# A change to a kernel

A Trainium2 kernel in raw Bass. Each change is traced through the code before it is run; then its result is given, and at the end why.

## The inputs

From the reference program:

~~~python
kernel_name = 'mk_xattn_ffn_d1_seqx_r8_3e4707'
~~~

The reference program's inputs, by name, type and shape:

~~~text
x: float32 [32, 64, 512]
ctx_4096: float32 [32, 64, 512]
pos_BxS2: int32 [32, 64]
mask_BxSxS2_ik0: int32 [32, 64, 64]
L0_xattn_Wq: float32 [512, 4096]
L0_xattn_Wk: float32 [512, 1024]
L0_xattn_Wv: float32 [512, 1024]
L0_xattn_Wo: float32 [4096, 512]
L0_ffn_weight: float32 [512, 512]
L0_ffn_bias: float32 [512]
L0_ffn_gate_w: float32 [8, 512]
L0_ffn_in_channel_scale: float32 [8, 512]
L0_ffn_out_channel_scale: float32 [8, 512]
~~~

## The kernel

This version passes the check below. Parts that the changes do not touch are left out, as marked.

~~~python
import concourse.bass as bass
from concourse import mybir
from contextlib import ExitStack
F32 = mybir.dt.float32
F32R = mybir.dt.float32r
I32 = mybir.dt.int32
ALU = mybir.AluOpType
ACT = mybir.ActivationFunctionType
AX = mybir.AxisListType
def attention_ffn(nc, x, ctx_in, pos, mask, wq, wk, wv, wo, ffn_w, ffn_bias, gate_w, in_scale, out_scale,
                  rope, out):
    B, S, E = x.shape
    D = 128
    H, KVH = wq.shape[1] // D, wk.shape[1] // D
    HG = H // KVH
    NE = gate_w.shape[0]
    MAXPOS = rope.shape[0]
    P = 128
    EC = E // P
    QT = 4
    TILES = B * S // P
    PAIRS = TILES // QT
    BT = PAIRS * P
    SLOTS = QT * KVH
    KQ = 1 + HG
    PROJ = KQ + 1
    CH = PROJ + HG
# ... lines 28 to 30 left out
    DUOS = PAIRS // 2
# ... lines 32 to 36 left out
    assert CH == 2 * RING and PROJ % WRING == 0 and BT == 512 and 2 * S == P and KVH == TJ + PAIRS + 2
    x_t = x.rearrange("(n b) s e -> n (b s) e", b=2)
# ... lines 39 to 44 left out
    stack = ExitStack()
    with stack:
        def sb(name, shape, dt=F32):
            return stack.enter_context(nc.sbuf_tensor(name, shape, dt))
        def sem(name):
            return stack.enter_context(nc.semaphore(name))
        xT_hi, xT_lo = (sb(n, [P, EC, 2 * BT], F32R) for n in ("xT_hi", "xT_lo"))
        cT_hi, cT_lo = (sb(n, [P, EC, 2 * BT], F32R) for n in ("cT_hi", "cT_lo"))
        acc = sb("acc", [P, 2 * PAIRS, E])
        cosT, sinT = sb("cosT", [P, 2 * BT]), sb("sinT", [P, 2 * BT])
        w_hi, w_lo = (sb(n, [P, WRING, EC, P], F32R) for n in ("w_hi", "w_lo"))
        wo_hi, wo_lo = (sb(n, [P, HG, E], F32R) for n in ("wo_hi", "wo_lo"))
        raw = sb("raw", [P, RING, E])
        qT = sb("qT", [P, HG // 2, 2 * BT])
        kT = sb("kT", [P, BT])
        vT = sb("vT", [P, BT])
        v_hi, v_lo = (sb(n, [P, PAIRS, D], F32R) for n in ("v_hi", "v_lo"))
        oT_hi, oT_lo = (sb(n, [P, PAIRS, HG, P], F32R) for n in ("oT_hi", "oT_lo"))
# ... lines 63 to 75 stand in the diff
        pos_one, pos_first = sb("pos_one", [P, 1], I32), sb("pos_first", [P, PAIRS], I32)
        s_stat, s_mv = sb("s_stat", [P, PAIRS, 6]), sb("s_mv", [P, PAIRS, 2])
        s_var, s_rstd = sb("s_var", [P, PAIRS]), sb("s_rstd", [P, PAIRS])
        half = sb("half", [P, PAIRS])
        x_stat, f_stat = sb("x_stat", [P, 6]), sb("f_stat", [P, 6])
        x_mv, f_mv = sb("x_mv", [P, 2]), sb("f_mv", [P, 2])
# ... lines 82 to 84 left out
        sgnT = sb("sgnT", [P, EC, E], F32R)
        in_sc, out_sc = sb("in_sc", [P, E], F32R), sb("out_sc", [P, E], F32R)
        route, routeT = sb("route", [P, P]), sb("routeT", [P, P], F32R)
        rexp = sb("rexp", [P, NE])
        rmax, rsum, rrec = sb("rmax", [P, 1]), sb("rsum", [P, 1]), sb("rrec", [P, 1])
        bias_b = sb("bias_b", [P, E])
        y = sb("y", [P, E])
        xs_hi, xs_lo = sb("xs_hi", [P, E], F32R), sb("xs_lo", [P, E], F32R)
        four_tiles = qT[:, :, :].rearrange("p a (b n) -> p (a b) n", n=E)
# ... lines 94 to 106 stand in the diff
                self.bank, self.tile, self.tile_T = bank, tile, tile_T
                self.route, self.routeT, self.rexp = route, routeT, rexp
                self.rmax, self.rsum, self.rrec = rmax, rsum, rrec
                self.xs_hi, self.xs_lo, self.y = xs_hi, xs_lo, y
        in_slot = FfnBuffers(f_stat[:, :], f_mv[:, :], f_var[:, :], f_rstd[:, :], aux[:, :], f_tile[:, :], fT[:, :], route[:, :], routeT[:, :], rexp[:, :],
                             rmax[:, :], rsum[:, :], rrec[:, :], xs_hi[:, :], xs_lo[:, :], y[:, :])
        at_end = [FfnBuffers(s_stat[:, p, :], s_mv[:, p, :], s_var[:, p:p + 1], s_rstd[:, p:p + 1],
                             [aux, sc_ps, tr_ps, o_ps[0]][p][:, :], raw[:, p, :], four_tiles[:, p, :],
                             swp[:, 0, bass.ts(p, P)], cT_hi[:, p, 0:P], rows[:, 32 * p:32 * p + NE],
                             rows[:, P + 4 * p:P + 4 * p + 1], rows[:, P + 4 * p + 1:P + 4 * p + 2],
                             rows[:, P + 4 * p + 2:P + 4 * p + 3],
                             xT_hi[:, p, E:2 * E], xT_lo[:, p, E:2 * E],
                             (cosT if p < 2 else sinT)[:, bass.ts(p % 2, E)]) for p in range(PAIRS)]
        assert QT % 2 == 0
        last_wo_hi, last_wo_lo = xT_hi[:, :, 0:E], xT_lo[:, :, 0:E]
# ... lines 122 to 124 left out
        x_in, c_in, rows_in, mask_in, res_in = (sem(n) for n in ("x_in", "c_in", "rows_in", "mask_in", "res_in"))
# ... lines 126 to 138 left out
        probs_tr, pT_h, pT_l = sem("probs_tr"), sem("pT_h"), sem("pT_l")
        pv_done, o_hi, o_lo, added, fill_ok = (sem(n) for n in ("pv_done", "o_hi", "o_lo", "added", "fill_ok"))
        pos_ok, rows_tr, rope_ok = sem("pos_ok"), sem("rows_tr"), sem("rope_ok")
        x_st1, x_st2, x_st3, x_st4, xn_ok = (sem(n) for n in ("x_st1", "x_st2", "x_st3", "x_st4", "xn_ok"))
        x_tr, x_hi, x_lo, c_tr, c_hi, c_lo = (sem(n) for n in ("x_tr", "x_hi", "x_lo", "c_tr", "c_hi", "c_lo"))
        f_st1, f_st2, f_st3, f_st4, fn_ok = (sem(n) for n in ("f_st1", "f_st2", "f_st3", "f_st4", "fn_ok"))
        fn_tr, fn_T, lg_done, rm_ok, re_ok, rr_ok = (sem(n) for n in ("fn_tr", "fn_T", "lg_done", "rm_ok", "re_ok", "rr_ok"))
        rt_ok, rt_tr, rt_hi, rt_lo = (sem(n) for n in ("rt_ok", "rt_tr", "rt_hi", "rt_lo"))
        isc_done, xs_ok, xs_h, xs_l, osc_done, osc_ok = (sem(n) for n in ("isc_done", "xs_ok", "xs_h", "xs_l", "osc_done", "osc_ok"))
        f_done, biased, y_mul, y_ok = (sem(n) for n in ("f_done", "biased", "y_mul", "y_ok"))
        LAST_STEPS, PRODUCT_STEP = 10, 6
        block = stack.enter_context(nc.Block())
        class Slot:
            def __init__(self, q, g, ffn, intake, residual=False):
                self.q, self.g = q, g
                self.U = q * KVH + g
                n = self.U if isinstance(self.U, int) else None
                self.number = n
                self.proj = n is None or n < SLOTS
                self.attn = n is None or 1 <= n <= SLOTS
                self.wo = n is None or n >= 2
                self.first_attn, self.first_proj = n == 1, n == 0
# ... lines 161 to 166 stand in the diff
                self.new_mask = isinstance(g, int) and g == 0 and (n is None or 0 < n < SLOTS)
        last_attention = Slot(QT, 0, False, False)
        def last_tile(p):
            return TILES - PAIRS + p, PAIRS + p, at_end[p]
        def run_slots(eng, slot, last_step, newest_first=False):
# ... lines 172 to 185 left out
        def quarter(eng, slot, q, has_ffn, has_intake):
            first = isinstance(q, int) and q == 0
# ... lines 188 to 195 left out
        def jobs_of(s):
            i = s.g - TJ
            t = tile_in(s, i if s.residual else s.g if isinstance(s.g, int) else s.g - PAIRS) if s.intake else None
            f = ((s.q - 1) * PAIRS + i, (1 - s.side) * PAIRS + i) if s.ffn else None
            return t, f, tile_in(s, i) if s.residual else None
        def loads_of(s):
            return FIRST_STREAM if s.first_proj else STREAM if s.proj else [PROJ + h for h in range(HG)]
        def ring_use(s, n):
            return (n % RING, n // RING + 1) if s.first_proj else ((n - HG) % RING, 2 * s.U + (n - HG) // RING + 1)
        def split_count(s, n):
            return n + 1 if s.first_proj else s.U * CH - HG + n + 1
# ... lines 207 to 210 left out
        def one(tile):
            return slice(tile, tile + 1) if isinstance(tile, int) else bass.ds(tile, 1)
        def span(start, n):
            return slice(start, start + n) if isinstance(start, int) else bass.ds(start, n)
        def row(buffer, tile):
            return buffer[:, one(tile), :].rearrange("p a n -> p (a n)")
        def row_of(dram, t):
            return dram[bass.ds(t, 1)].rearrange("a p n -> (a p) n")
        def by_chunk(bank):
            return bank[:, :].rearrange("p (c n) -> p c n", n=P)
# ... lines 221 to 227 stand in the diff
            h = j - 1
            dst = qT[:, h // 2, :].rearrange("p (b a s) -> p b a s", a=2, s=S)[:, :, h % 2, :]
            return dst, lambda ap: ap.rearrange("p (b s) -> p b s", s=S)
        def flat2(buffer):
            return buffer[:, :, :].rearrange("p b n -> p (b n)")
        def wait_alone(eng, semaphore, count):
            eng.wait_ge(semaphore, count)
# ... lines 235 to 247 stand in the diff
                    else:
                        grp = s.g
                    if not (s.first_proj and n < RING):
                        sp.wait_ge(wsplit_lo, split_count(s, n) - RING)
                    if c < PROJ:
                        src = (wk_c[:, :, bass.ts(grp, D)] if c == 0 else
                               wv_c[:, :, bass.ts(grp, D)] if c == PROJ - 1 else
                               wq_c[:, :, bass.ts(grp * HG + (c - 1), D)])
                        sp.dma_start(raw[:, r, :].rearrange("p (c n) -> p c n", n=P), src).then_inc(raw_in[r], 16)
                    else:
                        sp.dma_start(raw[:, r, :], wo[bass.ts(grp * HG + (c - PROJ), D), :]).then_inc(raw_in[r], 16)
                    if s.first_proj and n == 0:
                        for p in range(2):
                            sp.dma_start(acc[:, p, :], row_of(x_t, p)).then_inc(x_first_in[p], 16)
                if s.first_proj:
                    load_constants()
            def load_mask(q):
                for h in range(2):
                    sp.dma_start(msk[h * S:(h + 1) * S, :, :].rearrange("s n (b t) -> s n b t", b=2),
                                 mask_t[bass.ds(q * PAIRS, PAIRS)].rearrange("n s b t -> s n b t")).then_inc(mask_in, 16)
            def load_constants():
                sp.dma_start(fw, ffn_w.rearrange("(c p) n -> p c n", p=P)).then_inc(fw_in, 16)
                load_mask(0)
                sp.wait_ge(zeros_ok, 4)
                sp.dma_start(gate_raw[0:NE, :], gate_w).then_inc(gate_in, 16)
                for k in range(3):
                    sp.dma_start(in_raw[32 * k:32 * k + NE, :], in_scale).then_inc(sc_in, 16)
                    sp.dma_start(out_raw[32 * k:32 * k + NE, :], out_scale).then_inc(sc_in, 16)
# ... lines 276 to 282 stand in the diff
                    sp.wait_ge(gate_tr, 1)
                if s.new_mask:
                    sp.wait_ge(masked, s.U * DUOS)
                    load_mask(s.q)
                if s.number == SLOTS:
                    for h in range(HG):
                        r, _ = ring_use(s, h)
                        sp.wait_ge(wsplit_lo, split_count(s, h) - RING)
                        sp.dma_start(raw[:, r, :], wo[bass.ts((KVH - 1) * HG + h, D), :]).then_inc(raw_in[r], 16)
            for p in range(2):
                sp.dma_start(c_first[:, p, :], row_of(ctx_t, p)).then_inc(c_first_in[p], 16)
            run_slots(sp, slot, lambda s, step, p: None)
        @block.gpsimd
        def _(pool):
            def gather_rows(dst, positions):
                return nc.gpsimd.indirect_dma_start(dst, None, rope, bass.IndirectOffsetOnAxis(ap=positions, axis=0))
# ... lines 299 to 305 left out
            def split_lo(s, n):
                c, (r, _) = loads_of(s)[n], ring_use(s, n)
                pool.wait_ge(wsplit_hi, split_count(s, n))
                if c < PROJ:
                    hi, lo = (flat(w[:, rank(s, c) % WRING, :, :]) for w in (w_hi, w_lo))
                else:
                    hi, lo = (wo_hi, wo_lo) if s.proj else (last_wo_hi, last_wo_lo)
                    hi, lo = hi[:, c - PROJ, :], lo[:, c - PROJ, :]
                nc.gpsimd.tensor_tensor(lo, raw[:, r, :], hi.bitcast(F32), ALU.subtract).then_inc(wsplit_lo, 1)
            def rope_sum(s, j):
                pool.wait_ge(sin_done, s.U * KQ + j + 1)
                pool.wait_ge(cos_done, s.U * KQ + j + 1)
                dst, by_batch = rope_out(j)
                nc.gpsimd.tensor_tensor(dst, dst, by_batch(swp[:, j % 2, :]), ALU.add).then_inc(roped, 1)
# ... lines 320 to 331 left out
            def xs_lo_split(f, b):
                pool.wait_ge(xs_h, f + 1)
                nc.gpsimd.tensor_tensor(b.xs_lo, b.tile_T, b.xs_hi.bitcast(F32), ALU.subtract).then_inc(xs_l, 1)
            def add_residual(f, place, b):
                wait_alone(pool, y_mul, f + 1)
                nc.gpsimd.tensor_tensor(b.y, b.y, row(acc, place), ALU.add).then_inc(y_ok, 1)
            def first_projections(s):
                second = Slot(0, 1, False, False)
                for n in range(3, PROJ):
                    split_lo(s, n)
                    rope_sum(s, n - 3)
                split_lo(second, 0)
                rope_sum(s, KQ - 2)
                split_lo(second, 1)
                rope_sum(s, KQ - 1)
            def slot(s):
                t, f, residual = jobs_of(s)
                if s.first_proj:
                    return first_projections(s)
                if s.intake:
                    gather(t[0])
                    x_root(t[0])
                if s.ffn:
                    f_root(f[0], in_slot)
                if s.proj:
                    for n in range(2 if s.first_attn else 0, 3):
                        split_lo(s, n)
                if s.ffn:
                    add_bias(*f)
                if s.proj:
                    split_lo(s, 3)
                    split_lo(s, 4)
                    rope_sum(s, 0)
                    rope_sum(s, 1)
# ... lines 366 to 378 stand in the diff
                if s.number == 1:
                    pool.wait_ge(bias_in, 16)
                if s.new_mask:
                    wait_alone(pool, exped, s.U * DUOS)
                    nc.gpsimd.memset(scores[:, :, :], MASKED).then_inc(fill_ok, 1)
                if s.number == SLOTS:
                    for n in range(HG):
                        split_lo(s, n)
            def last_step(s, step, p):
                f, place, b = last_tile(p)
                if step == 0 and p == 0:
                    wait_alone(pool, roped, SLOTS * KQ)
                    nc.gpsimd.memset(swp[:, 0, :], 0.0).then_inc(route_ok, 1)
# ... lines 392 to 397 left out
                if step == 5:
                    xs_lo_split(f, b)
# ... lines 400 to 419 left out
        def _(act):
            def copy(dst, src):
                return nc.scalar.activation(dst, src, ACT.Copy)
            def scaled(dst, src):
                return nc.scalar.activation(dst, src, ACT.Copy, scale=ROOT_SCALE)
            def split_hi(s, n):
                c, (r, use) = loads_of(s)[n], ring_use(s, n)
                act.wait_ge(raw_in[r], 16 * use)
                if c < PROJ:
                    k = rank(s, c)
                    if not (s.first_proj and k < WRING):
                        act.wait_ge(proj_done, s.U * PROJ + k - WRING + 1)
                    hi = flat(w_hi[:, k % WRING, :, :])
                elif s.proj:
                    if s.wo:
                        act.wait_ge(outproj_done, (s.U - 1) * PAIRS)
                    hi = wo_hi[:, c - PROJ, :]
                else:
                    hi = last_wo_hi[:, c - PROJ, :]
                copy(hi, raw[:, r, :]).then_inc(wsplit_hi, 1)
            def v_in_rows(s):
                act.wait_ge(v_tr, s.U)
                if not s.first_attn:
                    act.wait_ge(pv_done, (s.U - 1) * DUOS)
                copy(flat2(v_hi), V_BANK[:, :]).then_inc(v_h, 1)
            def exp_duo(s, d, part=range(8)):
# ... lines 446 to 452 stand in the diff
                if 7 in part:
                    last.then_inc(exped, 1)
# ... lines 455 to 463 stand in the diff
                    act.wait_ge(outproj_done, (s.U - 2) * PAIRS + p + 1)
                copy(oT_hi[:, p, :, :].rearrange("p h (b s) -> p b h s", b=2), heads_of_o(p)).then_inc(o_hi, 1)
            def v_out(s):
                act.wait_ge(proj_done, s.U * PROJ + rank(s, PROJ - 1) + 1)
                if not s.first_proj:
                    act.wait_ge(v_tr, s.U)
                copy(vT[:, :], proj_bank(s, PROJ - 1)[:, :]).then_inc(vT_ok, 1)
            def c_split(t, place):
                act.wait_ge(c_tr, t + 1)
                copy(cT_hi[:, :, span(place * P, P)], by_chunk(aux)).then_inc(c_hi, 1)
# ... lines 474 to 477 left out
            def x_split(t, place):
                act.wait_ge(x_tr, t + 1)
                copy(xT_hi[:, :, span(place * P, P)], by_chunk(aux)).then_inc(x_hi, 1)
            def f_transposed(f, b):
                act.wait_ge(fn_tr, f + 1)
                copy(b.tile_T, b.bank).then_inc(fn_T, 1)
# ... lines 484 to 486 left out
            def route_hi(f, b):
                act.wait_ge(rt_tr, f + 1)
                copy(b.routeT, b.bank[:, 0:P]).then_inc(rt_hi, 1)
            def xs_split(f, b):
                act.wait_ge(xs_ok, f + 1)
                copy(b.xs_hi, b.tile_T).then_inc(xs_h, 1)
            def out_scales(f, b):
                act.wait_ge(osc_done, f + 1)
                if b is in_slot:
                    act.wait_ge(out_done, 16 * (f + 1))
                copy(b.y, b.bank).then_inc(osc_ok, 1)
            def store(f, b):
                act.wait_ge(y_ok, f + 1)
                nc.scalar.dma_start(row_of(out_t, f), b.y).then_inc(out_done, 16)
            def load_residual(t, place):
                nc.scalar.dma_start(row(acc, place), row_of(x_t, t)).then_inc(res_in, 16)
            def attend_last(s):
                for n in range(HG):
                    split_hi(s, n)
# ... lines 506 to 508 left out
                pT_hi_split(s, 0)
                exp_duo(s, 1, range(4, 8))
                out_hi(s, 0)
                out_hi(s, 1)
                pT_hi_split(s, 1)
            def first_attention(s):
                ffn_constants()
                split_hi(s, 2)
                v_in_rows(s)
                split_hi(s, 3)
                exp_duo(s, 0)
                split_hi(s, 4)
                split_hi(s, 5)
                exp_duo(s, 1)
                split_hi(s, 6)
# ... lines 524 to 536 stand in the diff
                split_hi(s, 4)
                act.wait_ge(fw_in, 16)
                for c in range(EC):
                    nc.scalar.activation(fw[:, c, :], fw[:, c, :], ACT.Sign).then_inc(fw_sgn, 1)
                split_hi(s, 5)
                act.wait_ge(sc_in, 16 * 6)
                copy(in_sc[:, :], in_raw[:, :]).then_inc(sc_hi, 1)
                copy(out_sc[:, :], out_raw[:, :]).then_inc(sc_hi, 1)
                second = Slot(0, 1, False, False)
                split_hi(second, 0)
                split_hi(second, 1)
            def slot(s):
                t, f, residual = jobs_of(s)
# ... lines 550 to 553 left out
                if s.first_attn:
                    return first_attention(s)
                if s.proj:
                    split_hi(s, 0)
                    split_hi(s, 1)
                if s.attn:
                    v_in_rows(s)
                if s.proj:
                    split_hi(s, 2)
                if s.intake:
                    c_split(*t)
                if s.ffn:
                    f_transposed(f[0], in_slot)
                if s.attn:
# ... lines 568 to 573 stand in the diff
                if s.ffn:
                    router_exp(f[0], in_slot)
                if s.proj:
# ... lines 577 to 601 stand in the diff
                if s.residual:
                    load_residual(*residual)
            def last_step(s, step, p):
                f, _, b = last_tile(p)
                if step == 0 and p == 1:
                    out_hi(last_attention, 2)
                    out_hi(last_attention, 3)
                piece = [None, f_transposed, router_exp, route_hi, xs_split, out_scales, None, None, None, store][step]
                if piece:
                    piece(f, b)
            def ffn_constants():
                act.wait_ge(gate_tr, 1)
                copy(gateT[:, :, :], by_chunk(GATE_BANK)[:, :, 0:NE]).then_inc(gate_ok, 1)
                for c in range(EC):
                    act.wait_ge(fw_tr, c + 1)
                    copy(sgnT[:, c, :], SGN_BANK[c][:, :]).then_inc(fw_ok, 1)
            def first_quarter():
                for p in range(PAIRS):
                    act.wait_ge(c_tr, p + 1)
                    copy(cT_hi[:, :, bass.ts(p, P)], by_chunk(C_BANK[p])).then_inc(c_hi, 1)
                    if p == 1:
                        split_hi(first_slot, 0)
                split_hi(first_slot, 1)
                split_hi(first_slot, 2)
                for p in range(PAIRS):
                    act.wait_ge(x_tr, p + 1)
                    copy(xT_hi[:, :, bass.ts(p, P)], by_chunk(X_BANK[p])).then_inc(x_hi, 1)
                for i in range(PAIRS // 2):
                    act.wait_ge(rows_tr, 2 * i + 2)
                    scaled(cosT[:, bass.ts(i, 2 * P)], ROWS_BANK[i][:, 0:2 * P])
                    scaled(sinT[:, bass.ts(i, 2 * P)], ROWS_BANK[i][:, 2 * P:4 * P]).then_inc(rope_ok, 2)
            nc.scalar.dma_start(pos_i[:, :], pos.rearrange("(n b) s -> (b s) n", b=2),
                                allow_slow_non_contiguous=True).then_inc(pos_in, 16)
            for p in (2, 3):
                nc.scalar.dma_start(c_first[:, p, :], row_of(ctx_t, p)).then_inc(c_first_in[p], 16)
            for p in (2, 3):
                nc.scalar.dma_start(acc[:, p, :], row_of(x_t, p)).then_inc(x_first_in[p], 16)
# ... lines 639 to 644 left out
        def _(dve):
            def lo_of(dst, src, hi):
                return nc.vector.tensor_tensor(dst, src, hi.bitcast(F32), ALU.subtract)
# ... lines 648 to 651 left out
            def soft_a(s, d):
                n = (s.U - 1) * DUOS + d
                if d == 0 and isinstance(s.g, int) and s.g == 1:
# ... lines 655 to 658 left out
                nc.vector.copy_predicated(
                    sc.rearrange("p i (a n) -> p i a n", a=2),
                    msk[:, 2 * d:2 * d + 2, :].unsqueeze(2).to_broadcast([P, 2, 2, P]),
                    DUO_BANK[d][:, :].rearrange("p (i a n) -> p i a n", i=2, a=2)).then_inc(masked, 1)
                dve.wait_ge(masked, n + 1)
                nc.vector.tensor_reduce(neg_max[:, d, :], sc.rearrange("p i (a t) -> p (i a) t", t=S),
                                        AX.X, ALU.max, negate=True).then_inc(maxed, 1)
            def soft_b(s, d):
                n = (s.U - 1) * DUOS + d
                e = probs[:, d, :].rearrange("p (k t) -> p k t", t=S)
                dve.wait_ge(exped, n + 1)
                nc.vector.reciprocal(srec[:, d, :], ssum[:, d, :]).then_inc(recd, 1)
                dve.wait_ge(recd, n + 1)
                nc.vector.tensor_tensor(e, e, srec[:, d, :].unsqueeze(2).to_broadcast([P, 8, S]),
                                        ALU.mult).then_inc(probs_ok, 1)
            def v_lo_split(s):
                dve.wait_ge(v_h, s.U)
# ... lines 676 to 682 stand in the diff
                      oT_hi[:, p, :, :].rearrange("p h (b s) -> p b h s", b=2)).then_inc(o_lo, 1)
            def rotate(s, j):
                k = j % 2
                here = span(s.side * BT, BT)
                dst, by_batch = rope_out(j)
                if s.attn and j == 0:
                    dve.wait_ge(scores_done, s.U * DUOS)
                bank = proj_bank(s, j)
                dve.wait_ge(proj_done, s.U * PROJ + rank(s, j) + 1)
                if s.first_proj:
                    dve.wait_ge(rope_ok, PAIRS)
                if j >= 2:
                    dve.wait_ge(roped, s.U * KQ + j - 1)
                elif not s.first_proj:
                    dve.wait_ge(roped, s.U * KQ - j)
                for to, of in ((slice(0, D // 2), slice(D // 2, D)), (slice(D // 2, D), slice(0, D // 2))):
                    last = nc.vector.tensor_tensor(swp[to, k, :], bank[of, :], sinT[to, here], ALU.mult)
                last.then_inc(sin_done, 1)
                nc.vector.tensor_tensor(dst, by_batch(bank[:, :]), by_batch(cosT[:, here]), ALU.mult).then_inc(cos_done, 1)
# ... lines 702 to 710 left out
            def x_stats(t):
                dve.wait_ge(x_in, 16 * (t - PAIRS + 1))
                tile_stats(x_tile[:, :], x_stat[:, :], x_mv[:, :], x_var[:, :], x_st1, x_st2, x_st3, t)
            def x_norm(t):
                dve.wait_ge(x_st4, t + 1)
                nc.vector.tensor_scalar(x_tile[:, :], x_tile[:, :], x_mv[:, 0:1], x_rstd[:, :],
                                        ALU.subtract, ALU.mult).then_inc(xn_ok, 1)
            def c_lo_split(t, place):
                dve.wait_ge(c_hi, t + 1)
                lo_of(cT_lo[:, :, span(place * P, P)], by_chunk(aux), cT_hi[:, :, span(place * P, P)]).then_inc(c_lo, 1)
            def x_lo_split(t, place):
                dve.wait_ge(x_hi, t + 1)
                lo_of(xT_lo[:, :, span(place * P, P)], by_chunk(aux), xT_hi[:, :, span(place * P, P)]).then_inc(x_lo, 1)
# ... lines 724 to 729 left out
            def router_max(f, b):
                dve.wait_ge(lg_done, f + 1)
                nc.vector.tensor_reduce(b.rmax, b.bank[:, 0:NE], AX.X, ALU.max, negate=True).then_inc(rm_ok, 1)
# ... lines 733 to 739 left out
            def route_lo(f, b):
                dve.wait_ge(rt_hi, f + 1)
                lo_of(b.routeT[64:96, :], b.bank[64:96, 0:P], b.routeT[64:96, :]).then_inc(rt_lo, 1)
            def scale_in(f, b):
                dve.wait_ge(isc_done, f + 1)
                nc.vector.tensor_tensor(b.tile_T, b.bank, b.tile_T, ALU.mult).then_inc(xs_ok, 1)
            def finish(f, b):
                dve.wait_ge(f_done, f + 1)
                dve.wait_ge(osc_ok, f + 1)
                nc.vector.tensor_tensor(b.y, b.bank, b.y, ALU.mult).then_inc(y_mul, 1)
            def attend_last(s):
# ... lines 751 to 757 left out
                pT_lo_split(s, 0)
# ... lines 759 to 762 left out
                pT_lo_split(s, 1)
            def first_attention(s):
                v_lo_split(s)
                soft_a(s, 0)
                soft_a(s, 1)
                rotate(s, 0)
                rotate(s, 1)
                soft_b(s, 0)
# ... lines 771 to 778 stand in the diff
                out_lo(s, 2)
                out_lo(s, 3)
            def slot(s):
                t, f, residual = jobs_of(s)
                if s.number == SLOTS:
                    return attend_last(s)
                if s.first_attn:
                    return first_attention(s)
                if s.intake:
                    pick_positions(t[0])
                    x_stats(t[0])
                if s.ffn:
                    dve.wait_ge(added, s.q * KVH * PAIRS)
                    f_stats(*f, in_slot)
                    f_norm(*f, in_slot)
                if s.wo:
                    add_out(s, 0)
                if s.attn:
# ... lines 797 to 799 left out
                if s.intake:
# ... lines 801 to 803 left out
                    add_out(s, 1)
                if s.attn:
                    soft_b(s, 0)
                if s.wo:
                    add_out(s, 2)
# ... lines 809 to 846 stand in the diff
                    wait_alone(dve, res_in, 16 * PAIRS * s.q)
            def last_step(s, step, p):
                f, place, b = last_tile(p)
                if step == 0:
                    add_out(s, p)
# ... lines 852 to 858 left out
                if step == 2:
                    router_max(f, b)
# ... lines 861 to 863 left out
                if step == 4:
                    scale_in(f, b)
# ... lines 866 to 878 left out
            def first_quarter():
# ... lines 880 to 883 left out
                for p in range(PAIRS):
                    dve.wait_ge(c_hi, p + 1)
                    here = bass.ts(p, P)
                    lo_of(cT_lo[:, :, here], by_chunk(C_BANK[p]), cT_hi[:, :, here]).then_inc(c_lo, 1)
# ... lines 888 to 897 left out
                for p in range(PAIRS):
                    nc.vector.tensor_scalar(x_first[p][:, :], acc[:, p, :], s_mv[:, p, 0:1], s_rstd[:, p:p + 1],
                                            ALU.subtract, ALU.mult).then_inc(xn_ok, 1)
                for p in range(PAIRS):
                    dve.wait_ge(x_hi, p + 1)
                    here = bass.ts(p, P)
                    lo_of(xT_lo[:, :, here], by_chunk(X_BANK[p]), xT_hi[:, :, here]).then_inc(x_lo, 1)
            def scales_lo():
                dve.wait_ge(sc_hi, 2)
                lo_of(in_sc[32:64, :], in_raw[32:64, :], in_sc[32:64, :]).then_inc(sc_lo, 1)
                lo_of(out_sc[32:64, :], out_raw[32:64, :], out_sc[32:64, :]).then_inc(sc_lo, 1)
# ... lines 909 to 911 left out
        def _(pe):
            def transpose(dst, src):
                return nc.tensor.transpose(dst, src, ident[:, :])
            def transpose_tile(bank, src):
                for c in range(EC):
                    last = transpose(bank[:, bass.ts(c, P)], src[:, bass.ts(c, P)])
                return last
            def split_products(bank, operands):
                last, n = None, len(operands)
                for i, (a_hi, a_lo, b_hi, b_lo) in enumerate(operands):
                    nc.tensor.matmul(bank, a_hi, b_hi, start=i == 0, stop=False)
                    nc.tensor.matmul(bank, a_hi, b_lo, start=False, stop=False)
                    last = nc.tensor.matmul(bank, a_lo, b_hi, start=False, stop=i == n - 1)
                return last
            def out_proj(s, p):
# ... lines 927 to 939 left out
                pe.wait_ge(o_lo, n + 1)
                hi, lo = (last_wo_hi, last_wo_lo) if s.after_last else (wo_hi, wo_lo)
                split_products(chunk[OUT_BANK[p]][:, :],
                               [(oT_hi[:, p, h, :], oT_lo[:, p, h, :], hi[:, h, :], lo[:, h, :])
                                for h in range(HG)]).then_inc(outproj_done, 1)
            def v_rows(s):
                pe.wait_ge(vT_ok, s.U)
                if not s.first_attn:
                    pe.wait_ge(o_lo, (s.U - 1) * PAIRS)
                for p in range(PAIRS):
                    last = transpose(V_BANK[:, bass.ts(p, D)], vT[:, bass.ts(p, P)])
                last.then_inc(v_tr, 1)
            def scores_of(s, d):
                n = (s.U - 1) * DUOS + d
                pe.wait_ge(roped, s.U * KQ)
                if not s.first_attn:
                    pe.wait_ge(pT_l, n - DUOS + 1)
                for p in (2 * d, 2 * d + 1):
                    for hp in range(HG // 2):
                        for b in range(2):
                            at, place = 2 * p + b, 4 * (p % 2) + 2 * hp + b
                            for a in range(2):
                                queries = slice(at * P + a * S, at * P + (a + 1) * S)
                                last = nc.tensor.matmul(DUO_BANK[d][a * S:(a + 1) * S, bass.ts(place, S)],
                                                        qT[:, hp, queries], kT[:, bass.ts(at, S)], start=True, stop=True)
                last.then_inc(scores_done, 1)
            def probs_T(s, d):
                n = (s.U - 1) * DUOS + d
                pe.wait_ge(probs_ok, n + 1)
                for k in range(4):
                    last = transpose(DUO_BANK[d][:, bass.ts(k, P)], probs[:, d, bass.ts(k, P)])
                last.then_inc(probs_tr, 1)
            def values(s, d):
                n = (s.U - 1) * DUOS + d
                pe.wait_ge(pT_l, n + 1)
                if d == 0:
# ... lines 976 to 988 stand in the diff
                if s.first_proj:
                    if j < 2:
                        pe.wait_ge(c_lo if j == 0 else x_lo, PAIRS)
                    elif j == 2:
                        pe.wait_ge(vT_ok, 1)
# ... lines 994 to 1012 left out
            def t_context(t):
                pe.wait_ge(c_in, 16 * (t - PAIRS + 1))
                transpose_tile(aux, c_tile).then_inc(c_tr, 1)
# ... lines 1016 to 1019 left out
            def t_x(t):
                pe.wait_ge(c_lo, t + 1)
                pe.wait_ge(xn_ok, t + 1)
                transpose_tile(aux, x_tile).then_inc(x_tr, 1)
            def t_f(f, b):
                pe.wait_ge(fn_ok, f + 1)
                transpose_tile(b.bank, b.tile).then_inc(fn_tr, 1)
            def t_logits(f, b):
                pe.wait_ge(fn_T, f + 1)
                for c in range(EC):
                    last = nc.tensor.matmul(b.bank[:, 0:NE], b.tile_T[:, bass.ts(c, P)], gateT[:, c, :],
                                            start=c == 0, stop=c == EC - 1)
                last.then_inc(lg_done, 1)
# ... lines 1033 to 1035 left out
            def t_in_scales(f, b):
                pe.wait_ge(rt_lo, f + 1)
                for c in range(EC):
                    last = nc.tensor.matmul(b.bank[:, bass.ts(c, P)], in_sc[:, bass.ts(c, P)], b.routeT,
                                            start=True, stop=True)
                last.then_inc(isc_done, 1)
# ... lines 1042 to 1044 left out
            def t_product(f, b):
                pe.wait_ge(osc_ok, f + 1)
                pe.wait_ge(xs_l, f + 1)
                for c in range(EC):
                    nc.tensor.matmul(b.bank, b.xs_hi[:, bass.ts(c, P)], sgnT[:, c, :], start=c == 0, stop=False)
                    last = nc.tensor.matmul(b.bank, b.xs_lo[:, bass.ts(c, P)], sgnT[:, c, :],
                                            start=False, stop=c == EC - 1)
                last.then_inc(f_done, 1)
            def attend_last(s):
# ... lines 1054 to 1061 left out
                values(s, 0)
# ... lines 1063 to 1067 left out
            def first_attention(s):
# ... lines 1069 to 1072 left out
                scores_of(s, 0)
                scores_of(s, 1)
                project(s, 1)
                project(s, 2)
                project(s, 3)
                probs_T(s, 0)
# ... lines 1079 to 1087 stand in the diff
                if s.first_proj:
                    return first_projections(s)
                if s.first_attn:
                    return first_attention(s)
                t, f = (job and job[0] for job in jobs_of(s)[:2])
                if s.wo:
                    out_proj(s, 0)
                if s.attn:
                    v_rows(s)
# ... lines 1097 to 1102 stand in the diff
                if s.wo:
                    out_proj(s, 1)
                    out_proj(s, 2)
                    out_proj(s, 3)
                if s.proj:
                    project(s, 0)
                if s.attn:
                    probs_T(s, 0)
                    probs_T(s, 1)
                if s.intake:
                    t_rows(t)
                    t_x(t)
                if s.ffn:
                    t_logits(f, in_slot)
                if s.proj:
# ... lines 1118 to 1123 stand in the diff
                    project(s, 2)
                if s.ffn:
# ... lines 1126 to 1133 stand in the diff
                    project(s, 4)
                if s.ffn:
                    t_product(f, in_slot)
                if s.proj:
                    project(s, 5)
            def last_step(s, step, p):
                f, _, b = last_tile(p)
                if step == 0:
                    if p == 1:
                        values(last_attention, 1)
# ... lines 1144 to 1146 left out
            def idle_products(count):
                for n in range(count):
                    nc.tensor.matmul(chunk[0][:, bass.ts(n % EC, P)], ident[:, :], ident[:, :], start=True, stop=True)
            def first_quarter():
# ... lines 1151 to 1158 left out
                for p in range(PAIRS):
                    pe.wait_ge(xn_ok, p + 1)
                    transpose_tile(X_BANK[p], x_first[p]).then_inc(x_tr, 1)
                pe.wait_ge(rows_first_in, 16 * PAIRS)
                for p in range(PAIRS):
                    bank, i = ROWS_BANK[p // 2], p % 2
                    transpose(bank[:, bass.ts(i, P)], rows_first[:, p, 0:P])
                    transpose(bank[:, bass.ts(2 + i, P)], rows_first[:, p, P:2 * P]).then_inc(rows_tr, 1)
            def ffn_constants():
# ... lines 1168 to 1172 left out
                for c in range(EC):
                    for o in range(EC):
                        last = transpose(SGN_BANK[c][:, bass.ts(o, P)], fw[:, o, bass.ts(c, P)])
                    last.then_inc(fw_tr, 1)
# ... lines 1177 to 1199 left out
~~~

## The check

Each version is built for the chip and then run in the instruction-level simulator with its race detector on. The run must end, and the outputs must be finite and agree with the reference within bounds. A version can fail by a data race, a semaphore race, a deadlock, NaN or inf, wrong values, a read of memory that it has not written, or a refusal by the build. The simulator fills memory that was never written with NaN and refuses most reads of bytes that still belong to an earlier tile.

## Change 1, to the kernel above

~~~diff
--- before.py
+++ after.py
@@ -63,13 +63,14 @@
         scores = sb("scores", [P, PAIRS, 2 * P])
         msk = sb("msk", [P, PAIRS, P], I32)
         probs = sb("probs", [P, DUOS, 8 * S])
-        pT_hi, pT_lo = (sb(n, [P, 2, 2 * P], F32R) for n in ("pT_hi", "pT_lo"))
+        pT_hi, pT_lo = (sb(n, [P, DUOS, 2, 2 * P], F32R) for n in ("pT_hi", "pT_lo"))
         swp = sb("swp", [P, 2, BT])
         ident = sb("ident", [P, P])
         neg_max = sb("neg_max", [P, DUOS, 8])
         ssum = sb("ssum", [P, DUOS, 8])
         srec = sb("srec", [P, DUOS, 8])
-        c_tile, x_tile, f_tile, fT = (sb(n, [P, E]) for n in ("c_tile", "x_tile", "f_tile", "fT"))
+        x_tile, c_tile = sb("x_tile", [P, E]), sb("c_tile", [P, E])
+        f_tile, fT = x_tile, c_tile
         rows = sb("rows", [P, 2 * P])
         pos_i = sb("pos_i", [P, TILES], I32)
         pos_f, pos_w = sb("pos_f", [P, TILES]), sb("pos_w", [P, TILES])
@@ -94,13 +95,15 @@
         fw, c_first, rows_first = acc[:, PAIRS:2 * PAIRS, :], four_tiles, scores
         in_raw, out_raw, gate_raw = probs[:, 0, :], probs[:, 1, :], c_tile
         chunk = [stack.enter_context(nc.psum_tensor(f"chunk{i}", [P, 512], F32)) for i in range(3)]
-        sc_ps, tr_ps, aux = (stack.enter_context(nc.psum_tensor(n, [P, 512], F32)) for n in ("sc_ps", "tr_ps", "aux"))
-        o_both = stack.enter_context(nc.psum_tensor("o_ps", [P, 2, 512], F32))
+        aux = stack.enter_context(nc.psum_tensor("aux", [P, 512], F32))
+        duo_both, o_both = (stack.enter_context(nc.psum_tensor(n, [P, 2, 512], F32)) for n in ("duo_ps", "o_ps"))
         o_ps = [o_both[:, i, :] for i in range(2)]
+        sc_ps, tr_ps = (duo_both[:, i, :] for i in range(2))
         DUO_BANK, V_BANK, TABLE_BANK = [sc_ps, tr_ps], o_ps[0], o_ps[1]
+        OUTPUTS = [o_both, duo_both]
         C_BANK, X_BANK = [aux, sc_ps, tr_ps, o_ps[0]], [chunk[2], o_ps[1], sc_ps, aux]
         ROWS_BANK, SGN_BANK, GATE_BANK = [tr_ps, o_ps[0]], [o_ps[0], sc_ps, tr_ps, aux], o_ps[1]
-        x_first = [x_tile, f_tile, fT, y]
+        x_first = [x_tile[:, :], swp[:, 0, :], swp[:, 1, :], y[:, :]]
         class FfnBuffers:
             def __init__(self, stat, mv, var, rstd, bank, tile, tile_T, route, routeT, rexp, rmax, rsum, rrec, xs_hi, xs_lo, y):
                 self.stat, self.mv, self.var, self.rstd = stat, mv, var, rstd
@@ -161,6 +164,7 @@
                 self.first_wo = n == 2
                 self.after_last = n == SLOTS + 1
                 self.ffn, self.intake, self.residual = ffn, intake, residual
+                self.past_ffn = intake and not residual and not isinstance(g, int)
                 side = q % 2
                 self.side = side
                 self.wo_side = side if not isinstance(g, int) or g >= 2 else 1 - side
@@ -221,7 +225,7 @@
         def flat(ap):
             return ap.rearrange("p c n -> p (c n)")
         def heads_of_o(p):
-            return o_both[:, :, bass.ts(p % 2, HG * S)].rearrange("p b (h s) -> p b h s", h=HG)
+            return OUTPUTS[p // 2][:, :, bass.ts(p % 2, HG * S)].rearrange("p b (h s) -> p b h s", h=HG)
         def rope_out(j):
             if j == 0:
                 return kT[:, :], lambda ap: ap
@@ -235,13 +239,20 @@
             eng.sem_inc(waits_passed, 1)
         @block.sync
         def _(sp):
-            def load_tile(t):
+            def load_x(s, t):
+                sp.wait_ge(x_tr, t)
+                if s.past_ffn:
+                    sp.wait_ge(fn_tr, s.q * PAIRS)
+                sp.dma_start(x_tile[:, :], row_of(x_t, t)).then_inc(x_in, 16)
+            def load_c(s, t):
                 sp.wait_ge(c_tr, t)
+                if s.past_ffn:
+                    sp.wait_ge(xs_l, s.q * PAIRS)
                 sp.dma_start(c_tile[:, :], row_of(ctx_t, t)).then_inc(c_in, 16)
-                sp.wait_ge(x_tr, t)
-                sp.dma_start(x_tile[:, :], row_of(x_t, t)).then_inc(x_in, 16)
             def load_weights(s):
                 for n, c in enumerate(loads_of(s)):
+                    if s.intake and n == 2:
+                        load_c(s, jobs_of(s)[0][0])
                     r, _ = ring_use(s, n)
                     if c >= PROJ:
                         grp = (s.g + KVH - 1) % KVH if isinstance(s.g, int) else s.g - 1
@@ -276,7 +287,7 @@
                 sp.dma_start(bias_b[:, :], ffn_bias.rearrange("(a n) -> a n", a=1).to_broadcast([P, E])).then_inc(bias_in, 16)
             def slot(s):
                 if s.intake:
-                    load_tile(jobs_of(s)[0][0])
+                    load_x(s, jobs_of(s)[0][0])
                 if s.proj:
                     load_weights(s)
                 if s.number == 1:
@@ -366,13 +377,13 @@
                     split_lo(s, 5)
                     split_lo(s, 6)
                     split_lo(s, 7)
+                if s.ffn:
+                    xs_lo_split(f[0], in_slot)
+                if s.proj:
                     rope_sum(s, 2)
-                if s.ffn:
-                    xs_lo_split(f[0], in_slot)
-                if s.proj:
-                    rope_sum(s, 3)
                     split_lo(s, 8)
                     split_lo(s, 9)
+                    rope_sum(s, 3)
                     rope_sum(s, 4)
                 if s.ffn:
                     add_residual(*f, in_slot)
@@ -446,7 +457,7 @@
                 n = (s.U - 1) * DUOS + d
                 act.wait_ge(maxed, n + 1)
                 if not s.first_attn:
-                    act.wait_ge(probs_tr, n - 1)
+                    act.wait_ge(probs_tr, n - DUOS + 1)
                 for k in part:
                     last = nc.scalar.activation(probs[:, d, bass.ts(k, S)], scores[:, 2 * d + k // 4, bass.ts(k % 4, S)], ACT.Exp,
                                                 bias=neg_max[:, d, k:k + 1], accum_out=ssum[:, d, k:k + 1])
@@ -455,9 +466,9 @@
             def pT_hi_split(s, d):
                 n = (s.U - 1) * DUOS + d
                 act.wait_ge(probs_tr, n + 1)
-                if not (s.first_attn and d == 0):
-                    act.wait_ge(pv_done, n)
-                copy(flat2(pT_hi), DUO_BANK[d][:, :]).then_inc(pT_h, 1)
+                if not s.first_attn:
+                    act.wait_ge(pv_done, n - DUOS + 1)
+                copy(flat(pT_hi[:, d, :, :]), DUO_BANK[d][:, :]).then_inc(pT_h, 1)
             def out_hi(s, p):
                 act.wait_ge(pv_done, (s.U - 1) * DUOS + p // 2 + 1)
                 if not s.first_attn:
@@ -524,13 +535,11 @@
                 split_hi(s, 7)
                 pT_hi_split(s, 0)
                 pT_hi_split(s, 1)
-                out_hi(s, 0)
-                out_hi(s, 1)
                 split_hi(s, 8)
                 split_hi(s, 9)
+                for p in range(PAIRS):
+                    out_hi(s, p)
                 v_out(s)
-                out_hi(s, 2)
-                out_hi(s, 3)
             def first_projections(s):
                 split_hi(s, 3)
                 v_out(s)
@@ -568,6 +577,7 @@
                     exp_duo(s, 0)
                     exp_duo(s, 1)
                     pT_hi_split(s, 0)
+                    pT_hi_split(s, 1)
                 if s.intake:
                     rope_tables(*t)
                     x_split(*t)
@@ -577,25 +587,26 @@
                     split_hi(s, 3)
                     split_hi(s, 4)
                 if s.attn:
-                    pT_hi_split(s, 1)
                     out_hi(s, 0)
                     out_hi(s, 1)
                 if s.ffn:
                     route_hi(f[0], in_slot)
                 if s.proj:
                     split_hi(s, 5)
-                    split_hi(s, 6)
-                    split_hi(s, 7)
-                if s.ffn:
-                    xs_split(f[0], in_slot)
                 if s.attn:
                     out_hi(s, 2)
                     out_hi(s, 3)
-                if s.ffn:
-                    out_scales(f[0], in_slot)
+                if s.proj:
+                    split_hi(s, 6)
+                    split_hi(s, 7)
+                if s.ffn:
+                    xs_split(f[0], in_slot)
                 if s.proj:
                     split_hi(s, 8)
                     split_hi(s, 9)
+                if s.ffn:
+                    out_scales(f[0], in_slot)
+                if s.proj:
                     v_out(s)
                 if s.ffn:
                     store(f[0], in_slot)
@@ -676,7 +687,7 @@
                 lo_of(flat2(v_lo), V_BANK[:, :], flat2(v_hi)).then_inc(v_ok, 1)
             def pT_lo_split(s, d):
                 dve.wait_ge(pT_h, (s.U - 1) * DUOS + d + 1)
-                lo_of(flat2(pT_lo), DUO_BANK[d][:, :], flat2(pT_hi)).then_inc(pT_l, 1)
+                lo_of(flat(pT_lo[:, d, :, :]), DUO_BANK[d][:, :], flat(pT_hi[:, d, :, :])).then_inc(pT_l, 1)
             def out_lo(s, p):
                 dve.wait_ge(o_hi, (s.U - 1) * PAIRS + p // 2 * 2 + 2)
                 lo_of(oT_lo[:, p, :, :].rearrange("p h (b s) -> p b h s", b=2), heads_of_o(p),
@@ -771,8 +782,8 @@
                 soft_b(s, 1)
                 rotate(s, 2)
                 pT_lo_split(s, 0)
+                pT_lo_split(s, 1)
                 rotate(s, 3)
-                pT_lo_split(s, 1)
                 out_lo(s, 0)
                 out_lo(s, 1)
                 rotate(s, 4)
@@ -809,38 +820,36 @@
                     add_out(s, 3)
                 if s.attn:
                     soft_b(s, 1)
-                if s.proj:
-                    rotate(s, 0)
-                if s.ffn:
-                    router_max(f[0], in_slot)
                 if s.attn:
                     pT_lo_split(s, 0)
+                    pT_lo_split(s, 1)
+                if s.ffn:
+                    router_max(f[0], in_slot)
+                if s.proj:
+                    rotate(s, 0)
                 if s.intake:
                     x_lo_split(*t)
                 if s.ffn:
                     routing(f[0], in_slot)
                 if s.proj:
                     rotate(s, 1)
-                if s.attn:
-                    pT_lo_split(s, 1)
                 if s.ffn:
                     route_lo(f[0], in_slot)
                 if s.attn:
                     out_lo(s, 0)
                     out_lo(s, 1)
+                if s.ffn:
+                    scale_in(f[0], in_slot)
                 if s.proj:
                     rotate(s, 2)
-                if s.ffn:
-                    scale_in(f[0], in_slot)
-                if s.proj:
                     rotate(s, 3)
                 if s.attn:
                     out_lo(s, 2)
                     out_lo(s, 3)
+                if s.proj:
+                    rotate(s, 4)
                 if s.ffn:
                     finish(f[0], in_slot)
-                if s.proj:
-                    rotate(s, 4)
                 if s.first_proj:
                     scales_lo()
                 if isinstance(s.g, int) and s.g == 1 and s.proj and s.number != 1:
@@ -976,13 +985,11 @@
                     pe.wait_ge(v_ok, s.U)
                     if s.intake:
                         pe.wait_ge(rope_ok, jobs_of(s)[0][0] + 1)
-                else:
-                    pe.wait_ge(o_lo, 2 * n)
                 for i in range(2):
                     for k, (v, probs_of) in enumerate(((v_hi, pT_hi), (v_hi, pT_lo), (v_lo, pT_hi))):
                         for b in range(2):
                             keys = slice(b * S, (b + 1) * S)
-                            last = nc.tensor.matmul(o_both[:, b, bass.ts(i, HG * S)], v[keys, 2 * d + i, :], probs_of[keys, i, :],
+                            last = nc.tensor.matmul(OUTPUTS[d][:, b, bass.ts(i, HG * S)], v[keys, 2 * d + i, :], probs_of[keys, d, i, :],
                                                     start=k == 0, stop=k == 2)
                 last.then_inc(pv_done, 1)
             def project(s, j):
@@ -1079,9 +1086,9 @@
                 probs_T(s, 1)
                 project(s, 4)
                 values(s, 0)
+                values(s, 1)
                 project(s, 5)
                 pe.wait_ge(sc_lo, 2)
-                values(s, 1)
             def slot(s):
                 if s.number == SLOTS:
                     return attend_last(s)
@@ -1097,6 +1104,8 @@
                     scores_of(s, 0)
                     scores_of(s, 1)
                 if s.intake:
+                    if s.past_ffn:
+                        pe.wait_ge(y_mul, s.q * PAIRS)
                     t_context(t)
                 if s.ffn:
                     t_f(f, in_slot)
@@ -1118,6 +1127,7 @@
                     project(s, 1)
                 if s.attn:
                     values(s, 0)
+                    values(s, 1)
                 if s.ffn:
                     t_route(f, in_slot)
                 if s.proj:
@@ -1126,8 +1136,6 @@
                     t_in_scales(f, in_slot)
                 if s.proj:
                     project(s, 3)
-                if s.attn:
-                    values(s, 1)
                 if s.ffn:
                     t_out_scales(f, in_slot)
                 if s.proj:
~~~

### Trace

1. Hunks in order.
- `pT_hi/pT_lo` gain a DUOS axis. `f_tile, fT` become `x_tile, c_tile`.
- PSUM: `sc_ps, tr_ps` become the halves of `duo_both`, and `OUTPUTS = [o_both, duo_both]`. `x_first` uses `swp[:, 0]` and `swp[:, 1]`.
- `past_ffn` is added, and `heads_of_o` picks `OUTPUTS[p // 2]`.
- SP: `load_x` and `load_c` are split, with waits on `fn_tr` and `xs_l`. `load_c` now sits before weight load 2.
- Pool: `xs_lo_split` and `rope_sum` are reordered.
- ACT: the `pT_hi_split` wait changes, and both attention orders change.
- DVE: the `pT_lo_split` index changes, and both orders change.
- PE: `values` loses its `o_lo` wait and is issued twice in a row. A `y_mul` wait precedes `t_context`.

2. Constants. `BT == 512` gives PAIRS 4 and DUOS 2, with S 64. Split indices run 0 to 9, so CH is 10, HG 4, KQ 5, PROJ 6 and RING 5. From `KVH == TJ + PAIRS + 2` and `g - PAIRS`, the reading that fits is TJ 2 and KVH 8: FFN at g = 2..5, with g = 0, 1, 6, 7 taking in tiles. The scheduling lines 188 to 195 are left out.

3. Space. Each pT buffer grows by 512 fp32, 2 KiB per partition, so +4 KiB in all. Two [P, 512] tiles go, -4 KiB. The net is zero. PSUM holds 3 + 1 + 2 + 2 = 8 banks. All still fits.

4. Shapes. `pT_hi[:, d, :, :]` is [P, 2, 256], and `flat` makes it 512 wide, equal to the bank. `probs_of[keys, d, i, :]` is 64 by 256. The output `OUTPUTS[d][:, b, bass.ts(i, 256)]` stays in one bank. `lo_of` has one PSUM input. `sc_ps` as a slice is used only by further slicing in the printed lines.

5. Accumulation bits. In `values`, i = 0 runs k = 0, 1, 2 in bank b, then i = 1 starts. Its start clears the whole bank's bits, as the Trainium skill's PSUM page says, but the first group is finished and its data stay. The two b groups sit in different banks, so row tiles never share one.

6. Does `values(s, 1)` overwrite transposed probabilities still being read? It writes both sc_ps and tr_ps. Its wait is `pT_l >= 2(U-1)+2`, meaning DVE has finished both banks, and each DVE read waited for `pT_h`. Both readers are done.

7. Can the next `scores_of` overwrite outputs 2 and 3 in `duo_both`? Its own `pT_l` wait does not cover that. `v_rows` just before it waits `o_lo >= (U-1)*4`, all four lows of the previous slot, each behind `o_hi`. The removed `o_lo >= 2n` wait protected `o_both` from the second duo, which now writes elsewhere. `values(s, 0)` still waits `v_ok` and `rope_ok`, and follows `v_rows`.

8. pT reuse. With d = 0 and U = 2, n = 2 and the wait is `pv_done >= 1`, the previous values(0). With d = 1 it is 2. DVE inherits this through `pT_h`. U = 1 is a first write and needs no wait.

9. Bank conflicts between ACT and DVE: `out_lo` waits `o_hi` for `p // 2 * 2 + 2`, so both highs of one output pair end before DVE reads it. ACT on pair 1 against DVE on pair 0 uses different banks.

10. `x_tile` as `f_tile`. At g = 2 `f_norm` overwrites it. DVE passed `x_lo_split` of g = 1, which waited `x_hi`, itself behind `x_tr`. At g = 6 `load_x` waits `fn_tr >= 4q`; the last FFN index is 4(q-1)+3, so the count matches. No intake load is issued during g = 2..5.

11. `c_tile` as `fT`. ACT's `c_split` at g = 1 waited `c_tr` before `f_transposed` writes. At g = 6 `load_c` waits `xs_l >= 4q`, the Pool read, which follows `xs_h`; logits and `scale_in` lie earlier on the chain. `gate_raw` is also c_tile, but SP waits `gate_tr` in slot 1, before the first intake load.

12. aux. The new order leaves `finish` reading aux late in slot 5. `t_context` at g = 6 waits `y_mul >= 4q`, which is exactly that read.

13. `x_first` in swp. Could `rotate(s, 0)` write swp before x transposes 1 and 2 end? It waits `rope_ok >= 4`. ACT raises that after waiting `x_tr` for all four tiles and then `rows_tr`. The reads are ordered. Whether another first-quarter user of swp exists in left-out lines cannot be seen.

14. Deadlock in an FFN slot. DVE `scale_in` now precedes `rotate(2)`. It needs `isc_done` from PE after `project(2)`, `t_route` and `route_lo`, and none of them needs rotate 2. Pool's `xs_lo_split` waits for ACT's `xs_split`, behind `out_hi(2)` and `(3)`; those need values(1), which PE issues before `project(2)`. `rope_sum(2)` then releases `rotate(4)`, which waits `roped >= 5U+3`. ACT splits 8 and 9 need raw data and, at most, early projections. `out_scales` needs `t_out_scales` after `project(3)`. `finish` last needs `t_product`, whose `xs_l` and `osc_ok` do not depend on `finish`. No cycle appears.

15. SP. At g = 6 it stalls on `xs_l` after loads 0 and 1, but all slot 5 loads are already issued, so slot 5 can finish. At g = 7 `load_x` waits on slot 6's `x_tr`, again with every slot 6 load issued.

16. First attention. PE issues `project(4)`, then both values. DVE does both pT lows before `rotate(3)`, needing only ACT's two highs. ACT does splits 8 and 9 before `out_hi`, and they need only projections already issued. `rotate(4)` after `out_lo(1)` is fed by values(0), which does not need it.

17. The tail. `values(last_attention, 1)` now writes sc_ps and tr_ps, which are the banks of end tiles 1 and 2. Can `t_f` of tile 1 overwrite outputs 2 and 3? `t_f` waits `fn_ok`, raised by DVE after that tile's statistics. ACT does `out_hi(2)` and `(3)` at step 0, p = 1. DVE's matching `out_lo` calls lie in lines 852 to 858, left out; each must precede `add_out` of its own tile, 2 or 3, whose product needs it. Whether they also precede tile 1's `f_norm` is not printed, and no printed line shows a fault. This stays the open point.

18. Weighing. The counts, banks and aliases traced above close on printed waits, the tail apart. The riskiest new access is the second output pair in `duo_both`: in the slots it is closed by `pe.wait_ge(o_lo, (s.U - 1) * PAIRS)`, and in the tail it rests partly on unprinted order. The expectation is a pass, with a race in the tail as the main alternative.

Verdict before the run: it passes the check (chance of passing: 82 in 100).

### Result

The version passed the check. It also gave the right result on a Trainium2 chip.

## Why change 1 passed

A near version failed with a data race:

~~~text
PsumBankConflict: PSUM bank conflict (core 0): PE WRITE(aux) and the earlier DVE READ(aux) both use PSUM bank 3, partitions 0-31, and nothing orders them: the earlier instruction is DVE instruction #562 and engine PE is only synchronized with DVE instructions through #561.
Prior Instruction I-4457 : DVE TensorTensor wait:S[osc_ok]>=R[DVE_tmp_4286] out=[dt.float32@y_set:[[512, 128], [1, 512]]] in=[dt.float32@aux_set:[[512, 128], [1, 512]], dt.float32@y_set:[[512, 128], [1, 512]]] op=AluOpType.mult  update:S[y_mul]++1
[cut]
~~~

From that version to this one:

~~~diff
--- before.py
+++ after.py
@@ -1105,4 +1105,6 @@
                     scores_of(s, 1)
                 if s.intake:
+                    if s.past_ffn:
+                        pe.wait_ge(y_mul, s.q * PAIRS)
                     t_context(t)
                 if s.ffn:
~~~

The easiest place to break is `aux` where the FFN tiles end. The change moves `finish(f[0], in_slot)` behind `rotate(s, 4)`. In the old order, PE's `pe.wait_ge(roped, s.U * KQ)` in `scores_of` depended on the last rotation and so covered the earlier `finish`, which reads `aux` through `b.bank`. In the new order that wait reaches only the rotation before it.

The near version shows the gap: PE writes `aux`, the earlier reader is DVE #562, and PE is synchronized only through #561. #562 is `finish`: it waits on `osc_ok`, multiplies `aux` by `y` and increments `y_mul`. #561 is likely the last product of `rotate(s, 4)`, and the PE write is likely the transpose in `t_context`, since the differing lines stand just before it.

`pe.wait_ge(y_mul, s.q * PAIRS)` closes this. FFN indices through quarter q end at (q-1)*4+3, so 4q increments include the last `finish`.

Between FFN slots `t_f` needs no such wait: it waits on `fn_ok`, which DVE's `f_norm` should raise after the previous slot's `finish`; that increment is in left-out lines. The deciding rule is the message's: a bank access must be ordered after the other engine's access. The Trainium skill's PSUM page gives the same hazard per bank and quadrant.

The trace in hindsight. The forecast was right. Step 12 decided it, with the right read and count, but it did not say that the move behind `rotate(s, 4)` took away the old protection. Step 18 then ranked another access as riskiest.

Step 10's "No intake load is issued during g = 2..5" does not hold in general. `jobs_of` picks `i if s.residual` inside `if s.intake`, and `past_ffn` tests `intake and not residual`, so residual slots that also take in a tile are provided for, likely in quarter 0 where no FFN runs. Step 2's list of intake slots is incomplete for the same reason. The aliasing still holds.

Step 2's TJ of 2 and step 17's tail order rested on left-out lines. The passing run settles the tail's order for the simulator; the chip run separately gave the right result.

To carry over. When a consumer's bank read is moved behind another instruction on its engine, find every later access to the bank by another engine whose wait covered the read only through that instruction, and check that a wait now covers the read again, directly or through other engines, with the right count.
